# A change to a kernel

A Trainium2 kernel in raw Bass. Each change is traced through the code before it is run; then its result is given, and at the end why.

## The inputs

The reference program's inputs, by name, type and shape:

~~~text
x: float32 [6250, 256]
src: int32 [100000]
dst: int32 [100000]
edge_attr_256: float32 [100000, 256]
edge_attr_64: float32 [100000, 64]
edge_weight: float32 [100000]
L0_gnn_W: float32 [256, 256]
L0_gnn_att_src: float32 [4, 64]
L0_gnn_att_dst: float32 [4, 64]
L0_gnn_bias: float32 [256]
L0_gnn_prelu_a: float32 [1]
L1_gnn_W1: float32 [256, 256]
L1_gnn_b1: float32 [256]
L1_gnn_W2: float32 [256, 256]
L1_gnn_b2: float32 [256]
L1_gnn_gamma: float32 [256]
L1_gnn_beta: float32 [256]
L2_gnn_W: float32 [256, 256]
L2_gnn_b: float32 [256]
L3_gnn_Wq: float32 [256, 256]
L3_gnn_bq: float32 [256]
L3_gnn_Wk: float32 [256, 256]
L3_gnn_bk: float32 [256]
L3_gnn_Wv: float32 [256, 256]
L3_gnn_bv: float32 [256]
L3_gnn_We: float32 [64, 32]
L3_gnn_be: float32 [32]
L3_gnn_Wo: float32 [256, 256]
L3_gnn_bo: float32 [256]
L3_gnn_ln1_g: float32 [256]
L3_gnn_ln1_b: float32 [256]
L3_gnn_ln2_g: float32 [256]
L3_gnn_ln2_b: float32 [256]
L3_gnn_W1: float32 [256, 1024]
L3_gnn_b1: float32 [1024]
L3_gnn_W2: float32 [1024, 256]
L3_gnn_b2: float32 [256]
L3_gnn_alpha: float32 [1]
L3_gnn_beta: float32 [1]
~~~

## The kernel

This version passes the check below. Parts that the changes do not touch are left out, as marked.

~~~python
import numpy as np
from contextlib import ExitStack, contextmanager
import concourse.bass as bass
from concourse import mybir
F32 = mybir.dt.float32
I32 = mybir.dt.int32
BF16 = mybir.dt.bfloat16
ALU = mybir.AluOpType
ACT = mybir.ActivationFunctionType
AX = mybir.AxisListType
P = 128
N = 6250
E = 100000
D = 256
NODE_TILES = -(-N // P)
EDGE_TILES = -(-E // P)
NT = 50
NP = NT * P
SPARE_ROW = NODE_TILES * P
GROUP = 4
RING = 4
STEPS = -(-(EDGE_TILES + NODE_TILES - 1) // (GROUP * RING)) * GROUP * RING
PASSES = STEPS // (GROUP * RING)
SEL_TILES = 7
IDX_ROWS = SEL_TILES * P
EA_TILES = STEPS - (NODE_TILES - 1)
# ... lines 27 to 34 left out
    def sem(name):
        held.append(nc.alloc_semaphore(name=name))
        return held[-1]
# ... lines 38 to 41 left out
class Chain:
    def __init__(self, eng, sem, base=0):
        self.eng, self.sem, self.base, self.n = eng, sem, base, 0
# ... lines 45 to 48 left out
    def wait(self):
        self.eng.wait_ge(self.sem, self.base + self.n)
    def then(self, ins):
        self.tick(ins)
        self.wait()
def passes(eng, count):
    yield 0
    with eng.Fori(1, count) as it:
        yield it
def wait_if_any(eng, sem, count):
    if not isinstance(count, int) or count > 0:
        eng.wait_ge(sem, count)
def one_ahead(eng, nc, table, top, ahead, now, depth=1):
    def one_pass(it, last):
        steps = None
        if table is not None:
            steps = load_indices(nc, eng, table, it * (RING * GROUP), RING * GROUP, top)
        for q in range(RING):
            if q + depth < RING:
                ahead(it, q + depth)
            elif not last:
                ahead(it + 1, q + depth - RING)
# ... lines 71 to 92 stand in the diff
    one_pass(PASSES - 1, True)
def load_indices(nc, eng, row, at, count, top):
    _, values = nc.values_load_multi_w_load_instructions(
        row[0:1, bass.ds(at, count)], engines=[eng.engine], min_val=0, max_val=top,
        skip_runtime_bounds_check_because="step tables are built in range by prepare()")
    return values
class Shared:
    pass
def allocate(nc, ctx):
    k = Shared()
    def sb(name, shape, dt=F32):
        return ctx.enter_context(nc.sbuf_tensor(name, shape, dt))
    def dram(name, shape, dt=F32):
        return nc.dram_tensor(name, shape, dt, kind="Internal").ap()
    k.lane = sb("lane", [P, 1])
    k.iota = sb("iota", [P, P])
    k.ident = sb("ident", [P, P])
    k.src_idx = sb("src_idx", [P, STEPS], I32)
    k.src = sb("src_f", [P, STEPS])
    k.dloc = sb("dloc", [P, STEPS])
    k.keep = sb("keep", [P, STEPS])
    k.weight = sb("weight", [P, STEPS])
    k.step_j = sb("step_j", [1, STEPS], I32)
    k.step_i = sb("step_i", [1, STEPS], I32)
    k.psum = ctx.enter_context(nc.psum_tensor("psum", [P, 8, 512], F32))
# ... lines 118 to 133 left out
def prepare(nc, k, src, dst, weight):
    with ExitStack() as ctx:
        def sb(name, shape, dt=F32):
            return ctx.enter_context(nc.sbuf_tensor(name, shape, dt))
        sem = ctx.enter_context(semaphores(nc))
# ... lines 139 to 144 left out
        bound = sb("p_bound", [P, NODE_TILES])
        below = sb("p_below", [P, SEL_TILES, NODE_TILES])
        last = sb("p_last", [NODE_TILES, 1])
        left = sb("p_left", [NODE_TILES, STEPS])
# ... lines 149 to 159 left out
        zero = sb("p_zero", [P, NT // 2, D])
# ... lines 161 to 167 left out
        block = ctx.enter_context(nc.Block())
        NOPEN = NODE_TILES - 1
        LAST_ROWS = STEPS - (SEL_TILES - 1) * P
        @block.sync
        def _(sp):
# ... lines 173 to 176 left out
            for c in range(SEL_TILES):
                rows = P if c < SEL_TILES - 1 else LAST_ROWS
                sp.wait_ge(rows_out, c + 1)
                for to, at, rows_of in ((k.rows_src, c * P, rowbuf[0:rows, c, 0, :]),
                                        (k.rows_key, c * P + 1, rowbuf[0:rows, c, 1, :]),
                                        (k.rows_weight, c * P, rowbuf[0:rows, c, 2, :])):
                    sp.dma_start(to[at:at + rows, :], rows_of).then_inc(stored, 16)
# ... lines 184 to 195 left out
        def _(act):
            act.wait_ge(zeroed, 1)
            for table in k.gcn:
                for half in table.rearrange("(h t p) d -> h p t d", h=2, p=P):
                    act.dma_start(half, zero[:]).then_inc(zero_out, 16)
            act.wait_ge(zero_out, 16 * 2 * len(k.gcn))
        @block.gpsimd
        def _(pool):
            pool.iota(step_i32[:], pattern=[[1, STEPS]], base=0, channel_multiplier=0).then_inc(iotas, 1)
            pool.iota(lane_i32[:], pattern=[[0, 1]], base=0, channel_multiplier=1).then_inc(iotas, 1)
            pool.memset(zero[:], 0.0).then_inc(zeroed, 1)
        @block.vector
        def _(dve):
# ... lines 209 to 214 left out
            ch.tick(dve.memset(k.keep[:, 0:1], 0.0))
# ... lines 216 to 232 left out
            dve.tensor_scalar(left[:], step[0:NODE_TILES, :], last[:, 0:1], None, ALU.is_gt).then_inc(left_ready, 1)
# ... lines 234 to 255 left out
            for c in range(SEL_TILES):
                rows = P if c < SEL_TILES - 1 else LAST_ROWS
# ... lines 258 to 270 left out
        def _(pe):
# ... lines 272 to 280 left out
            for c in range(SEL_TILES):
                rows = P if c < SEL_TILES - 1 else LAST_ROWS
# ... lines 283 to 293 left out
            for b in range(SEL_TILES):
                rows = P if b < SEL_TILES - 1 else LAST_ROWS
# ... lines 296 to 309 left out
def staged(stages):
    def loop(eng):
        def one_pass(it):
            for b in range(PAIRS):
                for lag, run in stages:
                    if b >= lag:
                        if not (isinstance(it, int) and it == NODE_PASSES):
                            run(it, b - lag)
                    elif not (isinstance(it, int) and it == 0):
                        run(it - 1, b - lag + PAIRS)
        one_pass(0)
        one_pass(1)
        with eng.Fori(2, NODE_PASSES) as it:
            one_pass(it)
        one_pass(NODE_PASSES)
    return loop
def transpose_pair(pe, psum_bank, rows, ident, halves=2):
# ... lines 327 to 331 left out
def gat_nodes(nc, k, x, w, att_src, att_dst):
    with ExitStack() as ctx:
        def sb(name, shape, dt=F32):
            return ctx.enter_context(nc.sbuf_tensor(name, shape, dt))
        sem = ctx.enter_context(semaphores(nc))
# ... lines 337 to 348 left out
        block = ctx.enter_context(nc.Block())
        CREDIT = PAIRS
        @block.sync
        def _(sp):
            sp.dma_start(wext[:, :, 0:D], w.rearrange("(h p) n -> p h n", p=P)).then_inc(w_landed, 16)
            sp.dma_start(att[:, 0, :], att_src.partition_broadcast(P)).then_inc(w_landed, 16)
            sp.dma_start(att[:, 1, :], att_dst.partition_broadcast(P)).then_inc(w_landed, 16)
            for it in passes(sp, NODE_PASSES):
                for b in range(PAIRS):
                    m = it * PAIRS + b
                    sp.wait_ge(turned, m + 1)
                    sp.dma_start(xin[b][:], pair(x, m)).then_inc(x_landed[b], 16)
        @block.gpsimd
        def _(pool):
            for it in passes(pool, NODE_PASSES):
                for b in range(PAIRS):
                    m = it * PAIRS + b
                    pool.wait_ge(h_ready, m + 1 + BANKS)
                    pool.dma_start(pair(k.hrow, m), hout[b][:, :, 0:260]).then_inc(stored[b], 16)
            for b in range(PAIRS):
                pool.wait_ge(stored[b], 16 * NODE_PASSES)
        @block.tensor
        def _(pe):
            pe.sem_inc(turned, CREDIT)
            pe.sem_inc(h_done, CREDIT)
# ... lines 374 to 390 left out
        def _(act):
            act.sem_inc(xt_ready, BANKS)
            for it in passes(act, NODE_PASSES):
                for b in range(PAIRS):
                    m = it * PAIRS + b
                    act.wait_ge(turned, m + 1 + CREDIT)
                    act.wait_ge(h_done, m + 1)
                    act.copy(xt[b][:].rearrange("p t h n -> p (t h n)"), k.psum[:, b % BANKS, :]).then_inc(xt_ready, 1)
        @block.vector
        def _(dve):
# ... lines 401 to 409 left out
            for it in passes(dve, NODE_PASSES):
                for b in range(PAIRS):
                    m = it * PAIRS + b
                    dve.wait_ge(h_done, m + 1 + CREDIT)
# ... lines 414 to 417 left out
def gat_scores(nc, k):
    H = 4
    with ExitStack() as ctx:
        def sb(name, shape, dt=F32):
            return ctx.enter_context(nc.sbuf_tensor(name, shape, dt))
        sem = ctx.enter_context(semaphores(nc))
        idx = [sb(f"s0_idx{q}", [P, GROUP], I32) for q in range(RING)]
        rows = [sb(f"s0_rows{q}", [P, GROUP, 260]) for q in range(RING)]
# ... lines 426 to 431 left out
        spread_ready, looked_up, added = sem("s0_spread_ready"), sem("s0_looked_up"), sem("s0_added")
        handed_out = sem("s0_handed_out")
        block = ctx.enter_context(nc.Block())
# ... lines 435 to 437 left out
        def _(act):
            for it in passes(act, PASSES):
                for q in range(RING):
                    g = it * RING + q
                    wait_if_any(act, gathered[q], it * (16 * GROUP))
                    act.copy(idx[q][:], k.src_idx[:, bass.ds(g * GROUP, GROUP)]).then_inc(idx_ready, 1)
                    act.wait_ge(spread_ready, g + 1)
                    act.dma_start(drow[q][:], dloc_rows[:, bass.ds(g * (GROUP * P), GROUP * P)]
                                  ).then_inc(drow_landed[q], 16)
        @block.gpsimd
        def _(pool):
            for it in passes(pool, PASSES):
                for q in range(RING):
                    g = it * RING + q
                    pool.wait_ge(idx_ready, g + 1)
                    pool.wait_ge(added, g + 1)
# ... lines 454 to 460 left out
        def _(sp):
            for it in passes(sp, PASSES):
                for q in range(RING):
                    g = it * RING + q
                    sp.wait_ge(gathered[q], (it + 1) * (16 * GROUP))
                    sp.dma_start(spill_rows[:, bass.ds(g * GROUP, GROUP), :], rows[q][:, :, 0:D]
                                 ).then_inc(spilled[q], 16)
            for q in range(RING):
                sp.wait_ge(spilled[q], 16 * PASSES)
        @block.vector
        def _(dve):
            dve.sem_inc(spread_ready, RING)
            dve.sem_inc(added, RING)
# ... lines 474 to 479 left out
            def add_group(it, q, _):
                g = it * RING + q
                dve.wait_ge(looked_up, g + 1 + 2)
                dve.wait_ge(gathered[q], (it + 1) * (16 * GROUP))
                dve.tensor_tensor(k.logits[:, bass.ds(g * GROUP, GROUP), 0:H], rows[q][:, :, D:D + H],
                                  k.psum[:, q % 2, 0:GROUP * H].rearrange("p (s h) -> p s h", s=GROUP), ALU.add
                                  ).then_inc(added, 1)
            one_ahead(dve, nc, None, None, spread_group, add_group)
        @block.tensor
        def _(pe):
# ... lines 490 to 496 left out
            def look_up(it, q, j):
# ... lines 498 to 500 left out
                pe.wait_ge(added, g + 1 + RING - 2)
# ... lines 502 to 516 left out
        def sb(name, shape, dt=F32):
            return ctx.enter_context(nc.sbuf_tensor(name, shape, dt))
        sem = ctx.enter_context(semaphores(nc))
# ... lines 520 to 524 left out
            def _(sp):
                for n, (at, blocks) in enumerate(batches):
                    sp.wait_ge(turn_ready, n + 1)
                    sp.dma_start(block_rows(k.scores, at, blocks),
                                 turn[n % RING][:, 0:blocks * P].rearrange("r (b l) -> r b l", b=blocks)
                                 ).then_inc(turn_out[n % RING], 16)
                for q in range(RING):
                    sp.wait_ge(turn_out[q], 16 * len(batches[q::RING]))
            @block.vector
            def _(dve):
                for n, (_, blocks) in enumerate(batches):
                    dve.wait_ge(turned, n + 1)
                    if n >= RING:
                        dve.wait_ge(turn_out[n % RING], 16 * (n // RING))
                    dve.tensor_copy(turn[n % RING][:, 0:blocks * P], k.psum[:, n % RING, 0:blocks * P]
                                    ).then_inc(turn_ready, 1)
            @block.tensor
            def _(pe):
                for n, (at, blocks) in enumerate(batches):
                    if n >= RING:
                        pe.wait_ge(turn_ready, n + 1 - RING)
                    for b in range(blocks):
                        ins = pe.transpose(k.psum[:, n % RING, b * P:(b + 1) * P],
                                           k.logits[:, (at + b) * BLK:(at + b + 1) * BLK, 0:H]
                                           .rearrange("p s h -> p (s h)"), k.ident[:])
                    ins.then_inc(turned, 1)
def softmax(nc, k, H, scale, leaky):
# ... lines 552 to 556 left out
    with ExitStack() as ctx:
        def sb(name, shape, dt=F32):
            return ctx.enter_context(nc.sbuf_tensor(name, shape, dt))
        sem = ctx.enter_context(semaphores(nc))
# ... lines 561 to 572 left out
        landed, key_landed, w_landed, tmp_landed = (sem(f"m{H}_{n}") for n in ("landed", "key", "w", "tmp"))
# ... lines 574 to 580 left out
        split = lambda t: t.rearrange("p (s l) -> p s l", l=P)
        with nc.Block() as block:
            @block.sync
            def _(sp):
                for h in range(H):
                    at = slice(h * CHUNKS, (h + 1) * CHUNKS)
                    sp.dma_start(split(logit[at, :]), score_rows[h]).then_inc(landed, 16)
                for a in range(OUTS):
                    sp.wait_ge(exp_done if a == 0 else best_ready if a == 1 else flags_ready, 1)
                    source = (best, logit, stop)[a]
                    for h in range(H):
                        at = slice(h * CHUNKS, (h + 1) * CHUNKS)
                        sp.dma_start(alpha_rows[a][h], split(source[at, 0:L])).then_inc(out_done, 16)
                sp.wait_ge(out_done, 16 * H * OUTS)
            @block.vector
            def _(dve):
# ... lines 597 to 599 left out
                ch.then(dve.tensor_scalar(key[:, 0:L + 1], stop[:], -BIG, None, ALU.mult))
                dve.wait_ge(landed, 16 * H)
                if leaky:
                    ch.then(dve.scalar_tensor_tensor(out=logit[:], in0=logit[:], scalar=0.2, in1=logit[:],
                                                     op0=ALU.mult, op1=ALU.max))
                if scale is not None:
                    dve.wait_ge(w_landed, 16 * H)
                    ch.then(dve.scalar_tensor_tensor(out=logit[:], in0=logit[:], scalar=scale, in1=weight[:],
                                                     op0=ALU.mult, op1=ALU.mult))
# ... lines 609 to 641 left out
                if leaky:
                    ch.then(dve.tensor_scalar(stop[:, 0:L], key[:, 1:L + 1], 0.0, None, ALU.is_lt))
                    ch.then(dve.tensor_tensor(key[:, 0:L], logit[:], best[:], ALU.subtract))
                    ch.then(dve.tensor_tensor(logit[:], stop[:, 0:L], best[:], ALU.mult))
# ... lines 646 to 651 left out
            def _(pe):
                for n in (1, 3):
                    pe.wait_ge(ask, n)
                    for a in range(2):
                        ins = pe.transpose(k.psum[0:1, 0, a * P:(a + 1) * P], ends[:, a:a + 1], k.ident[:])
                    ins.then_inc(got, 1)
                    pe.wait_ge(ask, n + 1)
                    pe.transpose(k.psum[:, 1, 0:1], carried[0:1, :], k.ident[0:1, 0:1]).then_inc(got, 1)
            @block.scalar
            def _(act):
                for h in range(H):
# ... lines 663 to 665 left out
                    act.dma_start(split(best[at, :]),
                                  k.rows_mask.rearrange("(c s) l -> c s l", c=CHUNKS)).then_inc(tmp_landed, 16)
                    if scale is not None:
                        act.dma_start(split(weight[at, :]),
# ... lines 670 to 675 left out
        with nc.Block() as block:
            @block.sync
            def _(sp):
                for n, (a, at, blocks) in enumerate(units):
                    if n >= RING:
                        sp.wait_ge(back_turned, n + 1 - RING)
                    sp.dma_start(turn[n % RING][:, 0:blocks * P].rearrange("r (b l) -> r b l", b=blocks),
                                 block_rows(k.alphas[a], at, blocks)).then_inc(back_in[n % RING], 16)
            @block.tensor
            def _(pe):
                for n, (a, at, blocks) in enumerate(units):
                    pe.wait_ge(back_in[n % RING], 16 * (n // RING + 1))
                    if n >= RING:
                        pe.wait_ge(back_out, n + 1 - RING)
                    for b in range(blocks):
                        ins = pe.transpose(k.psum[:, n % RING, b * P:(b + 1) * P],
                                           turn[n % RING][:, b * P:(b + 1) * P], k.ident[:])
                    ins.then_inc(back_turned, 1)
            @block.vector
            def _(dve):
                for n, (a, at, blocks) in enumerate(units):
                    dve.wait_ge(back_turned, n + 1)
                    dve.tensor_copy(k.aux[:, at * BLK:(at + blocks) * BLK, a * H:(a + 1) * H],
                                    k.psum[:, n % RING, 0:blocks * P].rearrange("p (s h) -> p s h", h=H)
                                    ).then_inc(back_out, 1)
def one_hot(dve, k, out, g):
    return dve.tensor_tensor(out[:], k.iota[:].unsqueeze(1).to_broadcast([P, GROUP, P]),
                             k.dloc[:, bass.ds(g * GROUP, GROUP)].unsqueeze(2).to_broadcast([P, GROUP, P]),
                             ALU.is_equal)
def attend(nc, k, H, outs):
    AUX = outs * H
    W = D + AUX
    with ExitStack() as ctx:
        def sb(name, shape, dt=F32):
            return ctx.enter_context(nc.sbuf_tensor(name, shape, dt))
# ... lines 711 to 782 stand in the diff
            for it in passes(pe, PASSES):
                for q in range(RING):
# ... lines 785 to 794 stand in the diff
    return t.rearrange("p t d -> p (t d)")
def over_tiles(row):
    return row.unsqueeze(1).to_broadcast([P, 2, D])
def norm_stats(dve, ch, value, stats, mean_var, var_ready):
    for t in range(2):
        ch.tick(dve.bn_stats(stats[:, t, :], value[:, t, :]))
    ch.wait()
    dve.sem_inc(ch.sem, 1)
    ch.n += 1
    for t in range(2):
        ins = dve.bn_aggr(mean_var[:, t, :], stats[:, t, :])
    ins.then_inc(var_ready, 1)
def norm_apply(dve, ch, out, value, mean_var, std):
    ch.then(dve.reciprocal(std[:], std[:]))
    for t in range(2):
        ch.tick(dve.tensor_scalar(out[:, t, :], value[:, t, :], mean_var[:, t, 0:1], std[:, t:t + 1],
                                    ALU.subtract, ALU.mult))
    ch.wait()
def gat_finish(nc, k, x, bias, slope):
    H = 4
    with ExitStack() as ctx:
        def sb(name, shape, dt=F32):
            return ctx.enter_context(nc.sbuf_tensor(name, shape, dt))
        sem = ctx.enter_context(semaphores(nc))
        own = sb("n1_own", [P, NT, H])
        top = sb("n1_top", [P, NT, H])
        scaled = sb("n1_scaled", [P, NT, H])
        den = sb("n1_den", [P, NT, H])
        bias_row, slope_col, eps = sb("n1_bias", [P, D]), sb("n1_slope", [P, 1]), sb("n1_eps", [P, 1])
        B = range(PAIRS)
# ... lines 825 to 839 left out
        block = ctx.enter_context(nc.Block())
        CREDIT = PAIRS
        heads = lambda t: t.rearrange("p t (h c) -> p t h c", h=H)
        def per_head(table, m):
            return table[:, bass.ds(2 * m, 2), :].unsqueeze(3).to_broadcast([P, 2, H, D // H])
        @block.sync
        def _(sp):
            sp.dma_start(bias_row[:], bias.partition_broadcast(P)).then_inc(consts, 16)
            sp.dma_start(slope_col[:], slope.partition_broadcast(P)).then_inc(consts, 16)
            for it in passes(sp, NODE_PASSES):
                for b in B:
                    m = it * PAIRS + b
                    sp.wait_ge(out_ready, m + 1)
                    sp.dma_start(xin[b][:], pair(x, m)).then_inc(loads[b], 16)
                    sp.dma_start(hin[b][:], pair(k.hrow, m)[:, :, 0:D]).then_inc(loads[b], 16)
        @block.gpsimd
        def _(pool):
            pool.wait_ge(coef_ready, 1)
            pool.wait_ge(consts, 32)
            def weigh_own(it, b):
                m = it * PAIRS + b
                pool.wait_ge(loads[b], (it + 1) * 32)
                for t in range(2):
                    w = own[:, bass.ds(2 * m + t, 1), :].rearrange("p o h -> p (o h)")
                    ins = pool.tensor_tensor(hin[b][:, t].rearrange("p (h c) -> p h c", h=H),
                                             hin[b][:, t].rearrange("p (h c) -> p h c", h=H),
                                             w.unsqueeze(2).to_broadcast([P, H, D // H]), ALU.mult)
# ... lines 867 to 871 left out
            def store(it, b):
                m = it * PAIRS + b
                pool.wait_ge(out_ready, m + 1 + CREDIT)
                pool.dma_start(pair(k.x1, m), out[b][:]).then_inc(stored[b], 16)
            staged([(0, weigh_own), (2, store)])(pool)
# ... lines 877 to 879 left out
        def _(act):
            act.wait_ge(diff_ready, 1)
            act.activation(scaled[:], scaled[:], ACT.Exp)
            act.activation(own[:], own[:], ACT.Exp).then_inc(exps_ready, 1)
            for it in passes(act, NODE_PASSES):
                for b in B:
                    act.wait_ge(var_ready, it * PAIRS + b + 1)
                    act.activation(std[b][:], mean_var[b][:, :, 1], ACT.Sqrt, bias=eps[:, 0:1]).then_inc(std_ready, 1)
        @block.vector
        def _(dve):
            dve.sem_inc(out_ready, CREDIT)
            ch = Chain(dve, chain)
            ch.tick(dve.memset(eps[:], LN_EPS))
            ch.then(dve.memset(k.acc[:, NODE_TILES:NT, :], 0.0))
            maxima, weights, flag = (k.acc[:, :, D + a * H:D + (a + 1) * H] for a in (1, 0, 2))
            ch.then(dve.tensor_tensor(own[:], k.att[:, :, 0:H], k.att[:, :, H:2 * H], ALU.add))
            ch.then(dve.scalar_tensor_tensor(out=own[:], in0=own[:], scalar=0.2, in1=own[:],
                                             op0=ALU.mult, op1=ALU.max))
            ch.then(dve.tensor_scalar(den[:], flag, -1.0, BIG, ALU.add, ALU.mult))
# ... lines 899 to 903 left out
            ch.then(dve.tensor_tensor(den[:], scaled[:], weights, ALU.mult))
# ... lines 905 to 907 left out
            ch.tick(dve.tensor_tensor(scaled[:], scaled[:], den[:], ALU.mult))
            ch.then(dve.tensor_tensor(own[:], own[:], den[:], ALU.mult))
            dve.sem_inc(coef_ready, 1)
            dve.wait_ge(consts, 32)
            def combine(it, b):
                m = it * PAIRS + b
                ch = Chain(dve, sum_chain, m * 9)
                for t in range(2):
                    a = scaled[:, bass.ds(2 * m + t, 1), :].rearrange("p o h -> p (o h)")
                    ch.tick(dve.tensor_tensor(
                        y[b][:, t].rearrange("p (h c) -> p h c", h=H),
                        k.acc[:, bass.ds(2 * m + t, 1), 0:D].rearrange("p o (h c) -> p (o h) c", h=H),
                        a.unsqueeze(2).to_broadcast([P, H, D // H]), ALU.mult))
# ... lines 921 to 939 left out
def gin_edges(nc, k, edge_attr):
    with ExitStack() as ctx:
        def sb(name, shape, dt=F32):
            return ctx.enter_context(nc.sbuf_tensor(name, shape, dt))
        sem = ctx.enter_context(semaphores(nc))
        R = 2 * GROUP
        idx = [sb(f"g_idx{q}", [P, GROUP], I32) for q in range(RING)]
        rows = [sb(f"g_rows{q}", [P, GROUP, D]) for q in range(RING)]
        attr = [sb(f"g_attr{q}", [P, GROUP, D]) for q in range(RING)]
        msg = [sb(f"g_msg{b}", [P, GROUP, D]) for b in range(2)]
        onehot = [sb(f"g_onehot{b}", [P, GROUP, P]) for b in range(2)]
        run = sb("g_run", [P, R, D])
# ... lines 952 to 954 left out
        passed, added, msg_ready = (sem(f"g_{n}") for n in ("passed", "added", "msg_ready"))
        onehot_ready, summed, chained, kept = (
            sem(f"g_{n}") for n in ("onehot_ready", "summed", "chained", "kept"))
        block = ctx.enter_context(nc.Block())
# ... lines 959 to 971 left out
        def _(pool):
            for it in passes(pool, PASSES):
                for q in range(RING):
                    pool.wait_ge(idx_landed[q], (it + 1) * 16)
                    pool.wait_ge(added, it * RING + q + 1)
                    pool.sem_inc(passed, 1)
                    for s in range(GROUP):
                        pool.indirect_dma_start(rows[q][:, s, :], None, k.x1,
                                                bass.IndirectOffsetOnAxis(ap=idx[q][:, s:s + 1], axis=0)
                                                ).then_inc(gathered[q], 16)
        @block.scalar
        def _(act):
            act.sem_inc(msg_ready, RING)
            act.sem_inc(kept, R)
            def relu_group(it, q):
                g = it * RING + q
                act.wait_ge(added, g + 1 + RING)
                act.wait_ge(summed, g * GROUP + GROUP)
                act.activation(flat(msg[q % 2][:]), flat(attr[q][:]), ACT.Relu).then_inc(msg_ready, 1)
            def keep_group(it, q, j):
                for s in range(GROUP):
                    st = (it * RING + q) * GROUP + s
                    act.wait_ge(chained, st + 1 + R)
                    act.wait_ge(kept, st + R)
                    act.copy(k.acc[:, bass.ds(j[q * GROUP + s], 1), 0:D].rearrange("p o w -> p (o w)"),
                             run[:, (q % 2) * GROUP + s, :]).then_inc(kept, 1)
            one_ahead(act, nc, k.step_j, NODE_TILES - 1, relu_group, keep_group)
        @block.vector
        def _(dve):
            dve.memset(run[:, R - 1, :], 0.0)
            dve.sem_inc(added, RING)
            dve.sem_inc(chained, R)
            dve.sem_inc(onehot_ready, 2)
            def add_group(it, q):
                g = it * RING + q
                dve.wait_ge(summed, g * GROUP + GROUP)
                one_hot(dve, k, onehot[q % 2], g).then_inc(onehot_ready, 1)
                dve.wait_ge(gathered[q], (it + 1) * (16 * GROUP))
                dve.wait_ge(attr_landed[q], (it + 1) * (16 * GROUP))
                dve.tensor_tensor(flat(attr[q][:]), flat(attr[q][:]), flat(rows[q][:]), ALU.add).then_inc(added, 1)
            def chain_group(it, q, _):
                for s in range(GROUP):
                    st = (it * RING + q) * GROUP + s
                    at = (q % 2) * GROUP + s
                    dve.wait_ge(summed, st + 1 + R)
                    dve.wait_ge(kept, st + 1)
                    dve.wait_ge(chained, st + R)
                    dve.scalar_tensor_tensor(out=run[:, at, :], in0=run[:, (at - 1) % R, :],
                                             scalar=k.keep[:, bass.ds(st, 1)], in1=k.psum[:, at, 0:D],
                                             op0=ALU.mult, op1=ALU.add).then_inc(chained, 1)
            one_ahead(dve, nc, None, None, add_group, chain_group)
        @block.tensor
        def _(pe):
            pe.sem_inc(summed, R)
            for it in passes(pe, PASSES):
                for q in range(RING):
# ... lines 1028 to 1030 left out
                    pe.wait_ge(onehot_ready, g + 1 + 2)
                    for s in range(GROUP):
                        pe.wait_ge(chained, g * GROUP + s + 1)
                        pe.matmul(k.psum[:, b * GROUP + s, 0:D], onehot[b][:, s, :], msg[b][:, s, :],
                                  start=True, stop=True).then_inc(summed, 1)
# ... lines 1036 to 1041 left out
def gin_nodes(nc, k, w1, b1, w2, b2, gamma, beta, w_next):
    with ExitStack() as ctx:
        def sb(name, shape, dt=F32):
            return ctx.enter_context(nc.sbuf_tensor(name, shape, dt))
        sem = ctx.enter_context(semaphores(nc))
        B = range(PAIRS)
# ... lines 1048 to 1060 left out
        landed = [sem(f"n2_landed{b}") for b in B]
# ... lines 1062 to 1070 left out
        block = ctx.enter_context(nc.Block())
        Z_BANK, OUT_BANK, MIX_BANK, H_BANK, NEXT_BANK = 0, 1, 2, 4, 6
        @block.sync
        def _(sp):
# ... lines 1075 to 1079 left out
            for it in passes(sp, NODE_PASSES):
                for b in B:
                    m = it * PAIRS + b
                    sp.wait_ge(out_ready, m + 1)
                    sp.dma_start(xin[b][:], pair(k.x1, m)).then_inc(landed[b], 16)
        @block.gpsimd
        def _(pool):
            pool.wait_ge(setup, 2)
            pool.wait_ge(consts, 16 * 7)
            def add_sums(it, b):
                m = it * PAIRS + b
                pool.wait_ge(landed[b], (it + 1) * 16)
                pool.wait_ge(z_turned, m + 1)
                pool.tensor_tensor(z[b][:], xin[b][:], k.acc[:, bass.ds(2 * m, 2), 0:D], ALU.add).then_inc(z_ready, 1)
# ... lines 1094 to 1096 left out
            def store(it, b):
# ... lines 1098 to 1104 left out
        def _(act):
# ... lines 1106 to 1110 left out
            def copy_z(it, b):
                act.wait_ge(z_turned, it * PAIRS + b + 1 + PAIRS)
                act.copy(flat(turned_sb[b][:]), k.psum[:, Z_BANK, :]).then_inc(z_copied, 1)
# ... lines 1114 to 1119 left out
            def root_inner(it, b):
                act.wait_ge(inner_var, it * PAIRS + b + 1)
                act.activation(std[b][:], mean_var[b][:, :, 1], ACT.Sqrt, bias=eps[:, 0:1]).then_inc(inner_std, 1)
            def root(it, b):
                act.wait_ge(var_ready, it * PAIRS + b + 1)
                act.activation(std[b][:], mean_var[b][:, :, 1], ACT.Sqrt, bias=eps[:, 0:1]).then_inc(std_ready, 1)
            def copy_out(it, b):
                act.wait_ge(out_turned, it * PAIRS + b + 1)
                act.copy(flat(turned_sb[b][:]), k.psum[:, OUT_BANK, :]).then_inc(out_copied, 1)
# ... lines 1129 to 1177 left out
        def _(dve):
            dve.sem_inc(out_ready, PAIRS)
            dve.sem_inc(h_taken, BANKS)
            dve.memset(k.acc[:, NODE_TILES:NT, :], 0.0).then_inc(setup, 1)
# ... lines 1182 to 1184 left out
            def residual(it, b):
                m = it * PAIRS + b
                ch = Chain(dve, inner_chain, m * 5)
                dve.wait_ge(landed[b], (it + 1) * 16)
# ... lines 1189 to 1215 left out
def gcn_edges(nc, k):
    with ExitStack() as ctx:
        def sb(name, shape, dt=F32):
            return ctx.enter_context(nc.sbuf_tensor(name, shape, dt))
        sem = ctx.enter_context(semaphores(nc))
# ... lines 1221 to 1223 left out
        onehot = [sb(f"c_onehot{b}", [P, GROUP, P]) for b in range(2)]
        same = [sb(f"c_same{b}", [P, GROUP, P]) for b in range(2)]
        dump = [sb(f"c_dump{b}", [P, GROUP, P]) for b in range(2)]
        before = [sb(f"c_before{b}", [P, GROUP]) for b in range(2)]
# ... lines 1228 to 1236 left out
        block = ctx.enter_context(nc.Block())
        src_rows = k.rows_src.rearrange("(o s) l -> o (s l)", o=1)
        @block.sync
        def _(sp):
            for it in passes(sp, PASSES):
                for q in range(RING):
                    g = it * RING + q
                    sp.wait_ge(built, g + 1)
                    sp.dma_start(srow[q][:].rearrange("p s l -> p (s l)"),
                                 src_rows[:, bass.ds(g * (GROUP * P), GROUP * P)].partition_broadcast(P)
                                 ).then_inc(srow_landed[q], 16)
        @block.vector
        def _(dve):
# ... lines 1250 to 1257 left out
            for it in passes(dve, PASSES):
                ch = Chain(dve, chain, it * OPS + FIRST)
                for q in range(RING):
# ... lines 1261 to 1265 left out
                    for s in range(GROUP):
                        st = g * GROUP + s
# ... lines 1268 to 1284 left out
        def _(pe):
            pe.sem_inc(mixed, 2)
            pe.sem_inc(spread, 2)
            def mix_group(it, q):
# ... lines 1289 to 1292 left out
                for s in range(GROUP):
                    ins = pe.matmul(k.psum[:, b, s * P:(s + 1) * P], onehot[b][:, s, :], same[b][:, s, :],
# ... lines 1295 to 1307 left out
            one_ahead(pe, nc, k.step_j, NODE_TILES - 1, mix_group, spread_group)
        @block.scalar
        def _(act):
            act.sem_inc(mix_ready, 2)
            act.sem_inc(update_ready, 2)
            def copy_mix(it, q):
# ... lines 1314 to 1317 left out
                act.copy(mix[b][:], k.psum[:, b, :]).then_inc(mix_ready, 1)
            def copy_update(it, q, _):
# ... lines 1320 to 1323 left out
                act.copy(flat(update[q][:]), flat(k.psum[:, 2 + 2 * b:4 + 2 * b, :])).then_inc(update_ready, 1)
            one_ahead(act, nc, None, None, copy_mix, copy_update)
        @block.gpsimd
        def _(pool):
            pool.sem_inc(passed, (RING - 1) * GROUP)
            for it in passes(pool, PASSES):
# ... lines 1330 to 1341 left out
            for a in range(GROUP):
                pool.wait_ge(scattered[a], 16 * PASSES * RING)
def gcn_nodes(nc, k, bias, gamma, beta, wq, wk, wv, bqkv):
    with ExitStack() as ctx:
        def sb(name, shape, dt=F32):
            return ctx.enter_context(nc.sbuf_tensor(name, shape, dt))
        sem = ctx.enter_context(semaphores(nc))
        B = range(PAIRS)
# ... lines 1350 to 1368 left out
        landed = [sem(f"n3_landed{b}") for b in B]
# ... lines 1370 to 1380 left out
        block = ctx.enter_context(nc.Block())
        QKV_BANK = 2
        @block.sync
        def _(sp):
            for n, w in enumerate((wq, wk, wv)):
                sp.dma_start(ws[n][:], w.rearrange("(h p) n -> p h n", p=P)).then_inc(consts, 16)
            sp.dma_start(bias_row[:], bias.partition_broadcast(P)).then_inc(consts, 16)
# ... lines 1388 to 1393 left out
            for it in passes(sp, NODE_PASSES):
                for b in B:
                    m = it * PAIRS + b
                    sp.wait_ge(taken, m + 1)
                    for a in range(GROUP):
                        sp.dma_start(sums[b][:, a], pair(k.gcn[a], m)).then_inc(landed[b], 16)
                    sp.dma_start(xin[b][:], pair(k.x2, m)).then_inc(landed[b], 16)
        @block.gpsimd
        def _(pool):
            def halve(it, b):
                pool.wait_ge(landed[b], (it + 1) * (16 * (GROUP + 1)))
                pool.tensor_tensor(flat(sums[b][:, 2]), flat(sums[b][:, 2]), flat(sums[b][:, 3]),
                                   ALU.add).then_inc(halved, 1)
                pool.tensor_tensor(xin[b][:], xin[b][:], over_tiles(bias_row[:]), ALU.add).then_inc(halved, 1)
            def store(it, b):
                m = it * PAIRS + b
                pool.wait_ge(out_ready, m + 1)
                pool.dma_start(pair(k.x3, m), out[b][:]).then_inc(stored[b], 16)
            def store_kv(it, b):
                m = it * PAIRS + b
                pool.wait_ge(kv_ready, m + 1 + BANKS)
                pool.dma_start(pair(k.kv, m), kv[b][:]).then_inc(kv_stored[b], 16)
            def lowest_part(it, b):
                m = it * PAIRS + b
                pool.wait_ge(mid_ready, m + 1)
# ... lines 1419 to 1425 stand in the diff
                pool.wait_ge(kv_stored[b], 16 * NODE_PASSES)
        @block.scalar
        def _(act):
            act.sem_inc(copied, BANKS)
            act.wait_ge(consts, 16 * 7)
            def root(it, b):
                act.wait_ge(var_ready, it * PAIRS + b + 1)
                act.activation(std[b][:], mean_var[b][:, :, 1], ACT.Sqrt, bias=eps[:, 0:1]).then_inc(std_ready, 1)
            def next_root(it, b):
                act.wait_ge(next_var, it * PAIRS + b + 1)
                act.activation(std[b][:], mean_var[b][:, :, 1], ACT.Sqrt, bias=eps[:, 0:1]).then_inc(next_std, 1)
            def copy_turned(it, b):
                act.wait_ge(turned, it * PAIRS + b + 1)
                act.copy(flat(turned_sb[b % 3][:]), k.psum[:, b % BANKS, :]).then_inc(copied, 1)
            def keep_rows(it, b):
                m = it * PAIRS + b
                bank = QKV_BANK + 3 * (b % BANKS)
                act.wait_ge(projected, m + 1)
                act.copy(k.q[:, bass.ds(2 * m, 2), 0, :], k.psum[:, bank, :].rearrange("p (t d) -> p t d", t=2)
                         ).then_inc(hi_ready, 1)
                act.copy(kv[b][:], k.psum[:, bank + 1:bank + 3, :]).then_inc(kv_ready, 1)
            def middle_part(it, b):
                m = it * PAIRS + b
                act.wait_ge(rest_ready, m + 1 + BANKS)
                act.copy(k.q[:, bass.ds(2 * m, 2), 1, :], rest[b % 3][:]).then_inc(mid_ready, 1)
            staged([(5, middle_part), (4, keep_rows), (2, copy_turned), (1, next_root), (0, root)])(act)
        @block.tensor
        def _(pe):
# ... lines 1454 to 1481 left out
            staged([(3, project), (2, turn_xn)])(pe)
        @block.vector
        def _(dve):
# ... lines 1485 to 1501 left out
            for n in range(3):
                for h in range(2):
                    ch.tick(dve.tensor_scalar(ws[n][:, h, :], ws[n][:, h, :], norm_cols[:, 0, h:h + 1], None, ALU.mult))
            ch.wait()
            dve.sem_inc(weights_ready, 1)
            def add_sums(it, b):
                m = it * PAIRS + b
                ch = Chain(dve, sum_chain, m * 6)
                dve.wait_ge(landed[b], (it + 1) * (16 * (GROUP + 1)))
                ch.then(dve.tensor_tensor(flat(y[b]), flat(y[b]), flat(sums[b][:, 1]), ALU.add))
                dve.wait_ge(halved, 2 * m + 2)
                ch.then(dve.tensor_tensor(flat(y[b]), flat(y[b]), flat(sums[b][:, 2]), ALU.add))
# ... lines 1514 to 1541 left out
            staged([(4, split_rest), (2, next_norm), (1, outer_norm), (0, add_sums)])(dve)
def att_scores(nc, k, edge_attr, we):
    H = 8
    DH = D // H
    EK = 65
    with ExitStack() as ctx:
        def sb(name, shape, dt=F32):
            return ctx.enter_context(nc.sbuf_tensor(name, shape, dt))
        sem = ctx.enter_context(semaphores(nc))
        we_sb = sb("s3_we", [EK, DH])
        idx = [sb(f"s3_idx{q}", [P, GROUP], I32) for q in range(RING)]
        rows = [sb(f"s3_rows{q}", [P, GROUP, 2 * D]) for q in range(RING)]
# ... lines 1554 to 1562 left out
        ones_ready, idx_ready, passed, spread_ready, looked_up, added, reduced, chain, handed_out = (
            sem(f"s3_{n}") for n in ("ones_ready", "idx_ready", "passed", "spread_ready", "looked_up", "added",
                                     "reduced", "chain", "handed_out"))
        block = ctx.enter_context(nc.Block())
# ... lines 1567 to 1569 left out
        def _(act):
            for it in passes(act, PASSES):
                for q in range(RING):
                    g = it * RING + q
                    wait_if_any(act, gathered[q], it * (16 * GROUP))
                    act.copy(idx[q][:], k.src_idx[:, bass.ds(g * GROUP, GROUP)]).then_inc(idx_ready, 1)
                    act.wait_ge(spread_ready, g + 1)
                    act.dma_start(drow[q][:], dloc_rows[:, bass.ds(g * (GROUP * P), GROUP * P)]
                                  ).then_inc(drow_landed[q], 16)
        @block.gpsimd
        def _(pool):
# ... lines 1581 to 1583 left out
            for it in passes(pool, PASSES):
                for q in range(RING):
                    g = it * RING + q
                    pool.wait_ge(idx_ready, g + 1)
                    pool.wait_ge(added, g + 1)
# ... lines 1589 to 1595 left out
        def _(sp):
# ... lines 1597 to 1610 left out
            for q in range(RING):
                sp.wait_ge(spilled[q], 16 * PASSES)
# ... lines 1613 to 1640 left out
        def _(dve):
            dve.sem_inc(spread_ready, RING)
            dve.sem_inc(added, RING)
# ... lines 1644 to 1650 left out
            def dot_group(it, q, _):
# ... lines 1652 to 1660 left out
                ins.then_inc(added, 1)
                dve.wait_ge(added, g + 1 + RING)
                dve.tensor_tensor(flat(dots[b][:]), flat(dots[b][:]), flat(k.psum[:, 2 * b:2 * b + 2, :]),
                                  ALU.mult).then_inc(chain, 1)
# ... lines 1665 to 1669 left out
def att_nodes(nc, k, wo, w1, w2, b1, rows, mixes, out_dram):
    H = 8
    FF = 1024
    NF = FF // P
    with ExitStack() as ctx:
        def sb(name, shape, dt=F32):
            return ctx.enter_context(nc.sbuf_tensor(name, shape, dt))
        sem = ctx.enter_context(semaphores(nc))
        B = range(PAIRS)
# ... lines 1679 to 1693 left out
        landed = [sem(f"n4_landed{b}") for b in B]
# ... lines 1695 to 1704 left out
        block = ctx.enter_context(nc.Block())
# ... lines 1706 to 1708 left out
        def _(sp):
# ... lines 1710 to 1713 left out
            for n in range(4):
                sp.dma_start(rows4[:, n, :], rows[n:n + 1, :].partition_broadcast(P)).then_inc(consts, 16)
            sp.dma_start(mix_col[:], mixes.partition_broadcast(P)).then_inc(consts, 16)
            for it in passes(sp, NODE_PASSES):
                for b in B:
                    m = it * PAIRS + b
                    sp.wait_ge(taken, m + 1)
                    sp.dma_start(xin[b][:], pair(k.x3, m)).then_inc(landed[b], 16)
        @block.gpsimd
        def _(pool):
# ... lines 1724 to 1734 left out
            def store(it, b):
# ... lines 1736 to 1742 left out
        def _(act):
# ... lines 1744 to 1746 left out
            def copy_avg(it, b):
                act.wait_ge(avg_turned, it * PAIRS + b + 1 + 2)
                act.copy(flat(turned_sb[b][:]), k.psum[:, AVG_BANK, :]).then_inc(avg_copied, 1)
            def attn_root(it, b):
                act.wait_ge(attn_var, it * PAIRS + b + 1)
                act.activation(std[b][:], mean_var[b][:, :, 1], ACT.Sqrt, bias=eps[:, 0:1]).then_inc(attn_std, 1)
            def copy_xn(it, b):
                act.wait_ge(xn_turned, it * PAIRS + b + 1)
                act.copy(flat(turned_sb[b][:]), k.psum[:, XN_BANK, :]).then_inc(xn_copied, 1)
            def hide(it, b):
                for half in range(2):
                    act.wait_ge(half_done, (it * PAIRS + b) * 2 + half + 1)
# ... lines 1759 to 1764 left out
            def root(it, b):
                act.wait_ge(var_ready, it * PAIRS + b + 1)
                act.activation(std[b][:], mean_var[b][:, :, 1], ACT.Sqrt, bias=eps[:, 0:1]).then_inc(std_ready, 1)
# ... lines 1768 to 1817 left out
        def _(dve):
# ... lines 1819 to 1828 left out
            def residual(it, b):
# ... lines 1830 to 1835 left out
                dve.wait_ge(landed[b], (it + 1) * 16)
# ... lines 1837 to 1942 left out
~~~

## The check

Each version is built for the chip and then run in the instruction-level simulator with its race detector on. The run must end, and the outputs must be finite and agree with the reference within bounds. A version can fail by a data race, a semaphore race, a deadlock, NaN or inf, wrong values, a read of memory that it has not written, or a refusal by the build. The simulator fills memory that was never written with NaN and refuses most reads of bytes that still belong to an earlier tile.

## Change 1, to the kernel above

~~~diff
--- before.py
+++ after.py
@@ -71,22 +71,6 @@
             now(it, q, steps)
     for q in range(depth):
         ahead(0, q)
-    one_pass(0, False)
-    with eng.Fori(1, PASSES - 1) as it:
-        one_pass(it, False)
-    one_pass(PASSES - 1, True)
-def step_ahead(eng, ahead, now):
-    def one_pass(it, last):
-        for q in range(RING):
-            for s in range(GROUP):
-                now(it, q, s)
-                if q + 2 < RING:
-                    ahead(it, q + 2, s)
-                elif not last:
-                    ahead(it + 1, q + 2 - RING, s)
-    for q in range(2):
-        for s in range(GROUP):
-            ahead(0, q, s)
     one_pass(0, False)
     with eng.Fori(1, PASSES - 1) as it:
         one_pass(it, False)
@@ -711,72 +695,85 @@
         sem = ctx.enter_context(semaphores(nc))
         rows = [sb(f"t{H}_rows{q}", [P, GROUP, D]) for q in range(RING)]
         msg = [sb(f"t{H}_msg{q}", [P, GROUP, W]) for q in range(RING)]
+        apart = [sb(f"t{H}_apart{b}", [P, GROUP, P]) for b in range(2)]
         onehot = [sb(f"t{H}_onehot{q}", [P, GROUP, P]) for q in range(RING)]
-        run = sb(f"t{H}_run", [P, 2 * GROUP, W])
+        one = sb(f"t{H}_one", [P, 1])
         landed = [sem(f"t{H}_landed{q}") for q in range(RING)]
-        weighed, aux_copied = sem(f"t{H}_weighed"), sem(f"t{H}_aux_copied")
-        onehot_ready, summed = sem(f"t{H}_onehot_ready"), sem(f"t{H}_summed")
-        chained, kept = sem(f"t{H}_chained"), sem(f"t{H}_kept")
+        weighed, one_weighed, aux_copied = sem(f"t{H}_weighed"), sem(f"t{H}_one_weighed"), sem(f"t{H}_aux_copied")
+        apart_ready, onehot_ready, summed = (
+            sem(f"t{H}_{n}") for n in ("apart_ready", "onehot_ready", "summed"))
+        added, cleared = sem(f"t{H}_added"), sem(f"t{H}_cleared")
         block = ctx.enter_context(nc.Block())
         spill_rows = k.spill.rearrange("s p d -> p s d")
         R = 2 * GROUP
         CREDIT = RING * GROUP
+        OWN = 3
+        def weigh(eng, q, st, s):
+            split = lambda t: t.rearrange("p (h c) -> p h c", h=H)
+            a = k.aux[:, bass.ds(st, 1), 0:H].rearrange("p o h -> p (o h)")
+            return eng.tensor_tensor(split(msg[q][:, s, 0:D]), split(rows[q][:, s, :]),
+                                     a.unsqueeze(2).to_broadcast([P, H, D // H]), ALU.mult)
         @block.sync
         def _(sp):
             for it in passes(sp, PASSES):
                 for q in range(RING):
                     g = it * RING + q
                     sp.wait_ge(weighed, g + 1)
+                    sp.wait_ge(one_weighed, g + 1)
                     sp.dma_start(rows[q][:], spill_rows[:, bass.ds(g * GROUP, GROUP), :]).then_inc(landed[q], 16)
         @block.gpsimd
         def _(pool):
             pool.sem_inc(weighed, RING)
+            half = NT // 2
+            pool.memset(k.acc[:, half:NT, :], 0.0).then_inc(cleared, 1)
             for it in passes(pool, PASSES):
                 for q in range(RING):
                     g = it * RING + q
                     pool.wait_ge(landed[q], (it + 1) * 16)
                     pool.wait_ge(summed, g * GROUP + GROUP)
                     for s in range(GROUP):
-                        split = lambda t: t.rearrange("p (h c) -> p h c", h=H)
-                        a = k.aux[:, bass.ds(g * GROUP + s, 1), 0:H].rearrange("p o h -> p (o h)")
-                        ins = pool.tensor_tensor(split(msg[q][:, s, 0:D]), split(rows[q][:, s, :]),
-                                                 a.unsqueeze(2).to_broadcast([P, H, D // H]), ALU.mult)
+                        if s != OWN:
+                            ins = weigh(pool, q, g * GROUP + s, s)
                     ins.then_inc(weighed, 1)
         @block.scalar
         def _(act):
-            act.sem_inc(aux_copied, RING)
-            act.sem_inc(kept, R)
-            def copy_aux(it, q):
+            act.wait_ge(cleared, 2)
+            def part_group(it, q):
+                g = it * RING + q
+                act.wait_ge(onehot_ready, g + 1)
+                for s in range(GROUP):
+                    ins = act.activation(apart[q % 2][:, s, :], k.iota[:], ACT.Abs,
+                                         bias=k.dloc[:, bass.ds(g * GROUP + s, 1)], scale=-1.0)
+                ins.then_inc(apart_ready, 1)
+            def mark_group(it, q, _):
                 g = it * RING + q
                 act.wait_ge(summed, g * GROUP + GROUP)
                 act.copy(msg[q][:, :, D:W], k.aux[:, bass.ds(g * GROUP, GROUP), 0:AUX]).then_inc(aux_copied, 1)
-            def keep_group(it, q, j):
+                act.wait_ge(apart_ready, g + 1)
+                act.activation(flat(onehot[q][:]), flat(apart[q % 2][:]), ACT.Relu, bias=one[:, 0:1], scale=-1.0
+                               ).then_inc(onehot_ready, 1)
+            act.sem_inc(onehot_ready, 2)
+            one_ahead(act, nc, None, None, part_group, mark_group)
+        @block.vector
+        def _(dve):
+            dve.sem_inc(one_weighed, RING)
+            dve.sem_inc(added, R)
+            dve.memset(k.acc[:, 0:NT // 2, :], 0.0).then_inc(cleared, 1)
+            dve.memset(one[:], 1.0).then_inc(cleared, 1)
+            dve.wait_ge(cleared, 3)
+            def weigh_own(it, q):
+                g = it * RING + q
+                dve.wait_ge(landed[q], (it + 1) * 16)
+                dve.wait_ge(summed, g * GROUP + GROUP)
+                weigh(dve, q, g * GROUP + OWN, OWN).then_inc(one_weighed, 1)
+            def add_group(it, q, j):
                 for s in range(GROUP):
                     st = (it * RING + q) * GROUP + s
-                    act.wait_ge(chained, st + 1 + R)
-                    act.wait_ge(kept, st + R)
-                    act.copy(k.acc[:, bass.ds(j[q * GROUP + s], 1), 0:W].rearrange("p o w -> p (o w)"),
-                             run[:, (q % 2) * GROUP + s, :]).then_inc(kept, 1)
-            one_ahead(act, nc, k.step_j, NODE_TILES - 1, copy_aux, keep_group, 2)
-        @block.vector
-        def _(dve):
-            dve.memset(run[:, R - 1, :], 0.0)
-            dve.sem_inc(chained, R)
-            def mark_step(it, q, s):
-                st = (it * RING + q) * GROUP + s
-                dve.wait_ge(summed, st + 1)
-                dve.tensor_scalar(onehot[q][:, s, :], k.iota[:], k.dloc[:, bass.ds(st, 1)], None,
-                                  ALU.is_equal).then_inc(onehot_ready, 1)
-            def chain_step(it, q, s):
-                st = (it * RING + q) * GROUP + s
-                at = (q % 2) * GROUP + s
-                dve.wait_ge(summed, st + 1 + CREDIT)
-                dve.wait_ge(kept, st + 1)
-                dve.wait_ge(chained, st + R)
-                dve.scalar_tensor_tensor(out=run[:, at, :], in0=run[:, (at - 1) % R, :],
-                                         scalar=k.keep[:, bass.ds(st, 1)], in1=k.psum[:, at, 0:W],
-                                         op0=ALU.mult, op1=ALU.add).then_inc(chained, 1)
-            step_ahead(dve, mark_step, chain_step)
+                    dve.wait_ge(summed, st + 1 + CREDIT)
+                    dve.wait_ge(added, st + R)
+                    at = k.acc[:, bass.ds(j[q * GROUP + s], 1), 0:W].rearrange("p o w -> p (o w)")
+                    dve.tensor_tensor(at, at, k.psum[:, (q % 2) * GROUP + s, 0:W], ALU.add).then_inc(added, 1)
+            one_ahead(dve, nc, k.step_j, NODE_TILES - 1, weigh_own, add_group, 2)
         @block.tensor
         def _(pe):
             pe.sem_inc(summed, CREDIT)
@@ -785,10 +782,11 @@
                     g = it * RING + q
                     b = q % 2
                     pe.wait_ge(weighed, g + 1 + RING)
-                    pe.wait_ge(aux_copied, g + 1 + RING)
-                    pe.wait_ge(onehot_ready, (g + 1) * GROUP)
+                    pe.wait_ge(one_weighed, g + 1 + RING)
+                    pe.wait_ge(aux_copied, g + 1)
+                    pe.wait_ge(onehot_ready, g + 1 + 2)
                     for s in range(GROUP):
-                        pe.wait_ge(chained, g * GROUP + s + 1)
+                        pe.wait_ge(added, g * GROUP + s + 1)
                         pe.matmul(k.psum[:, b * GROUP + s, 0:W], onehot[q][:, s, :], msg[q][:, s, :],
                                   start=True, stop=True).then_inc(summed, 1)
 def flat(t):
@@ -1419,7 +1417,7 @@
                 pool.tensor_tensor(k.q[:, bass.ds(2 * m, 2), 2, :], rest[b % 3][:], k.q[:, bass.ds(2 * m, 2), 1, :],
                                    ALU.subtract).then_inc(lo_ready, 1)
             pool.wait_ge(consts, 16 * 7)
-            staged([(0, halve), (1, store), (4, store_kv), (5, lowest_part)])(pool)
+            staged([(5, lowest_part), (0, halve), (4, store_kv), (1, store)])(pool)
             pool.wait_ge(lo_ready, NT // 2 + 2)
             for b in B:
                 pool.wait_ge(stored[b], 16 * NODE_PASSES)
~~~

### Trace

1. The diff, hunk by hunk.
   - Helpers: `step_ahead` is deleted.
   - `attend` allocation: `run` and its semaphores `chained`, `kept` go. `apart[2]`, `one` [P,1], `one_weighed`, `apart_ready`, `added`, `cleared` arrive, with `OWN = 3` and the helper `weigh`.
   - SP: an extra wait on `one_weighed` before `rows[q]` is reloaded.
   - Pool: memset of `k.acc[:, 25:50]`, then it weighs s = 0, 1, 2 only.
   - ACT: wait `cleared >= 2`; the one-hot is built through Abs and Relu; aux copy retained.
   - DVE: memsets of `k.acc[:, 0:25]` and `one`; it weighs s = 3 and adds PSUM into `k.acc` at step j.
   - PE: waits renumbered to `one_weighed`, `aux_copied`, `onehot_ready`, `added`.
   - `gcn_nodes`: Pool stage order becomes lowest_part, halve, store_kv, store.

2. `step_ahead` was used by the old `attend` DVE code, which is replaced by `one_ahead(..., 2)`. No printed use remains. Space: `run` was 8·W·4 bytes, at least 8 KiB per partition. `apart` is 2·4·128·4 = 4096 bytes and `one` is small, so the total shrinks.

3. `rows[q]` reuse. SP for g waits `weighed >= g+1` and `one_weighed >= g+1`, both with credit 4. For g = 4 the value 5 requires group 0 to be weighed by Pool and by DVE. Groups 0 to 3 start on credit. Both readers of `rows` are covered, by the two separate semaphores.

4. `msg[q]` reuse. Pool, `weigh_own` and `mark_group` each wait `summed >= 4g+4` with credit 16. For g = 4 that is 20 = 16 + 4, so all matmuls of group 0 have completed. The writers are disjoint: Pool s = 0..2, DVE s = 3 in columns 0:D, ACT columns D:W. PE waits for all three: `weighed >= g+5`, `one_weighed >= g+5`, `aux_copied >= g+1` (its credit is gone, so the lower number is right).

5. One-hot values. `apart` is |dloc − iota|, and Relu(1 − apart) gives 1 at equality and 0 at any other integer distance. For integer `dloc` this matches `is_equal`; an out-of-range value gives 0. ACT may read the [P,1] bias from SBUF. Abs and Relu are in every table set, by the Trainium skill's page "ScalarE: Activation LUTs".

6. `apart` and `onehot_ready`. ACT posts credit 2 before `one_ahead`. `part_group` g = 0 and g = 1 need 1 and 2 and pass. g = 2 needs 3, the Relu of group 0, which frees `apart[0]`. `mark_group(g)` waits `apart_ready >= g+1`; the increment is on the last of four Abs instructions in ACT's strict FIFO. PE waits `onehot_ready >= g+3`, exactly group g's Relu. Its increments all come from ACT, the credit first and then the Relus in order, hence this count has no ambiguity.

7. PSUM. PE waits `added >= st+1` with credit 8: st = 8 needs 9, so the add of step 0 has read the bank. DVE waits `summed >= st+17`, the matmul of st. The adds wait `added >= st+8`, so each sees the previous write of `k.acc`. The add has one PSUM and one SBUF input, legal on DVE. Middle trip: st = 400 waits for 417 = 16 + 401 sums. In the last pass `last` suppresses further `weigh_own` calls.

8. Accumulation. Before, a run was multiplied by `keep` and copied; now each step is added into tile j from a zero start. Each tile's sum is the same. The zeros for tiles 0..49 come from both memsets, and DVE waits `cleared >= 3`, which is every increment (Pool 1, DVE 2), before its first add. That wait is unambiguous.

9. ACT's wait on the same semaphore. `act.wait_ge(cleared, 2)` is the only wait that could cover `one`. The increments are:
   - Pool: `pool.memset(k.acc[:, half:NT, :], 0.0).then_inc(cleared, 1)`;
   - DVE: `dve.memset(k.acc[:, 0:NT // 2, :], 0.0).then_inc(cleared, 1)`;
   - DVE: `dve.memset(one[:], 1.0).then_inc(cleared, 1)`.
   
   Pool and DVE are not ordered with each other. Value 2 can be Pool plus DVE's acc memset, with `one` unwritten, or DVE's two with Pool still running. So two different sets of increments meet the wait.

10. Is `one` protected by another line? ACT reads it in `mark_group(0)` as `bias=one[:, 0:1]`. The waits before it are `summed >= 4` (met by PE's credit of 16), `apart_ready >= 1` (ACT's own) and `onehot_ready` in `part_group` (ACT's own credit). None leads back to DVE's memset of `one`. In time the small memset probably lands during the eight Abs instructions, which makes the value likely right, yet nothing orders it. The same slip is thus a latent data race on `one`; but the ambiguous wait comes first in ACT's stream.

11. Deadlock in `attend`? DVE's `weigh_own(g+2)` waits for sums of group g−2, already consumed by `add_group(g−2)`, and for `landed`, which depends on weighings of g−2. ACT's `part_group(g+1)` waits for its own Relu of g−1. No cycle.

12. `gcn_nodes` reordering. In slot b, `lowest_part(b−5)` now precedes `halve(b)`. It waits for `middle_part(b−5)`, first in ACT's slot b. That needs `split_rest(b−5)`, first in DVE's slot b−1, and ACT's slot b−1, whose `root(b−1)` needs `halve(b−1)`, already issued by Pool. `halve(b)` is not needed by any of these. `store(b−1)` now follows `store_kv(b−4)`, which needs `keep_rows(b−4)` from ACT's slot b and `project(b−4)` from PE's slot b−1. No printed link back to `store(b−1)` is seen; the bodies of `project` and `outer_norm` are left out.

13. Weighing. Ring, PSUM and accumulator counts hold, and the stage reorder shows no cycle. The fault is `act.wait_ge(cleared, 2)` against three increments from two unordered engines. It exists on every schedule, since either pair can satisfy it, and it is met in the first `attend` before the unordered read of `one`. The forecast is a semaphore race, with a data race on `one` as the second possibility.

Verdict before the run: it fails with a semaphore race (chance of passing: 7 in 100).

### Result

The version failed with a semaphore race.

~~~text
SemaphoreRace: Activation (I-2743) waits for semaphore $111 t4_cleared >= 2, which can be met by Pool (I-2576) (incremented it to 1), DVE (I-3009) (incremented it to 2) and also by DVE (I-3009) (incremented it to 2), DVE (I-3010) (incremented it to 3): on hardware the wait may pass after either.
~~~

## Trying a fix

Step 9 found it. In the message, Pool (I-2576) is the memset of `k.acc[:, half:NT, :]`; DVE (I-3009) and DVE (I-3010) are its memsets of `k.acc[:, 0:NT // 2, :]` and `one`. A repair must make ACT's `t4_cleared` wait count all three, as DVE's does, which also orders `one` (step 10).

~~~diff
--- before.py
+++ after.py
@@ -738,5 +738,5 @@
         @block.scalar
         def _(act):
-            act.wait_ge(cleared, 2)
+            act.wait_ge(cleared, 3)
             def part_group(it, q):
                 g = it * RING + q
~~~

Three increments of one exist, so only the complete set meets 3, and the memset of `one` is ordered before ACT's Relu. Pool and DVE issue their memsets before any wait, so the longer wait closes no cycle; no count or buffer size changes. The remaining risk is a fault that the early stop hid: the rings in `attend`, or the new Pool order in `gcn_nodes` against bodies left out. The counts recounted in the trace make a pass likely. Chance of passing: 88 in 100.

The patched version passed the check.

The run confirms that requiring all three increments removes the semaphore race, and no second fault shows; the patched version was not run on a chip. The patch cures the fault but adds order: ACT touches neither half of `k.acc` here, yet it now waits for Pool's memset before its first Abs. "A repair must make ACT's `t4_cleared` wait count all three" is too strong: a separate semaphore for Pool's memset would also do.

## Why change 1 failed

The rule is the message's "on hardware the wait may pass after either". An increment that a wait does not count is safe when it is ordered after the wait or after the counted increments. Pool's is ordered after neither ACT's wait nor DVE's two, so the wait at 2 races.

Before the change ACT had no `one` to wait for: DVE built the one-hots with `is_equal`, and `k.acc` was written by whole copies.

On a chip, too, the value 2 can leave the read of `one` unordered; no run on a chip is shown, so actual harm there is not observed.

The trace in hindsight. The forecast was right. Step 9 decided it and holds. Step 10's unordered read of `one` is absent from the patched version, where ACT's wait includes that memset. The pass found no deadlock in the `gcn_nodes` reordering, which step 12 left open over the unprinted `project` and `outer_norm`; no run tested that hunk alone. Step 10's timing remark was an estimate.

To carry over. When a change adds a setup semaphore raised by two unordered engines, check each waiter's threshold: a threshold below the total of the increments is safe where each increment left uncounted is ordered after the wait or after the counted increments. Otherwise it can be met without the write that the waiter needs; waiting for the total, as `dve.wait_ge(cleared, 3)` did, or giving the two engines separate semaphores removes the doubt.
